# Opening pair of layer-0 attention passes: new order of key-tile steps and a direct on-chip load of the second pass's rows

A Trainium2 kernel in raw Bass, reviewed for correctness before it was run.

## The reference

~~~python
import numpy as np
import jax
import jax.numpy as jnp
def _softmax(x, axis=-1):
    return jax.nn.softmax(x, axis=axis)
def _gelu(x):
    return jax.nn.gelu(x, approximate=True)
def _silu(x):
    return jax.nn.silu(x)
def _sigmoid(x):
    return jax.nn.sigmoid(x)
def _layernorm(x, axis=-1, eps=1e-05):
    m = jnp.mean(x, axis=axis, keepdims=True)
    v = jnp.var(x, axis=axis, keepdims=True)
    return (x - m) / jnp.sqrt(v + eps)
def _scatter_add(tgt, idx, src, axis=0):
    return tgt.at[idx].add(src)
def _segment_sum(src, seg, n):
    return jax.ops.segment_sum(src, seg, n)
kernel_name = 'mk_seq_postln_d2_jaxref_r8_2391ac'
def setup_inputs(seed: int=0):
    np.random.seed(seed)
    _w = jnp.asarray
    def _L0_attn_setup():
        import jax, jax.numpy as jnp
        import numpy as np
        B, N, C, H = (2, 256, 128, 16)
        D = C // H
        EPS = 1e-12
        def l2norm(t):
            n = jnp.linalg.norm(t, axis=-1, keepdims=True)
            return t / jnp.maximum(n, EPS)
        key = jax.random.key(seed)
        k1, k2, k3 = jax.random.split(key, 3)
        x = jax.random.normal(k1, (B, N, C), dtype=jnp.float32)
        qkv_w = jax.random.normal(k2, (3 * C, C), dtype=jnp.float32) * (1.0 / np.sqrt(C))
        temperature = jnp.ones((H, 1, 1), dtype=jnp.float32)
        proj_w = jax.random.normal(k3, (C, C), dtype=jnp.float32) * (1.0 / np.sqrt(C))
        proj_b = jnp.zeros((C,), dtype=jnp.float32)
        return {'x': x, 'qkv_w': qkv_w, 'temperature': temperature, 'proj_w': proj_w, 'proj_b': proj_b}
    _L0_attn_in = _L0_attn_setup()
    def _L0_ffn_setup():
        import jax, jax.numpy as jnp
        import numpy as np
        B, S, IN, OUT = (4, 1024, 128, 128)
        EPS = 1e-06
        def _xla_quantized_matmul(x2d, weight_q, weight_scale):
            amax = jnp.max(jnp.abs(x2d), axis=-1, keepdims=True)
            x_scale = jnp.maximum(amax, EPS) / 127.0
            x_q = jnp.clip(jnp.round(x2d / x_scale), -128, 127).astype(jnp.int8)
            acc = jax.lax.dot_general(x_q, weight_q, (((1,), (1,)), ((), ())), preferred_element_type=jnp.int32)
            return acc.astype(jnp.float32) * x_scale * weight_scale[None, :]
        key = jax.random.key(seed)
        k1, k2, k3, k4 = jax.random.split(key, 4)
        x = jax.random.normal(k1, (B, S, IN), dtype=jnp.float32)
        weight_q = jax.random.randint(k2, (OUT, IN), -128, 128, dtype=jnp.int32).astype(jnp.int8)
        weight_scale = jax.random.uniform(k3, (OUT,), dtype=jnp.float32, minval=0.001, maxval=0.01)
        bias = jax.random.normal(k4, (OUT,), dtype=jnp.float32) * 0.01
        return {'x': x, 'weight_q': weight_q, 'weight_scale': weight_scale, 'bias': bias}
    _L0_ffn_in = _L0_ffn_setup()
    def _L1_attn_setup():
        import math
        import jax, jax.numpy as jnp
        import numpy as np
        DIM = 128
        N_HEADS = 16
        HEAD_DIM = DIM // N_HEADS
        SEQ_LEN = 256
        BASE = 10000.0
        EPS = 1e-05
        def rope_cache(seq_len, dim):
            pos = jnp.arange(seq_len, dtype=jnp.float32)[:, None]
            di = jnp.arange(0, dim, 2, dtype=jnp.float32) / dim
            theta = pos * jnp.exp(-di * math.log(BASE))
            cos = jnp.repeat(jnp.cos(theta), 2, axis=1)
            sin = jnp.repeat(jnp.sin(theta), 2, axis=1)
            return (cos, sin)
        def rotate_half(x):
            x1 = x[..., ::2]
            x2 = x[..., 1::2]
            return jnp.concatenate((-x2, x1), axis=-1)
        def layernorm(x, gamma, beta):
            mu = jnp.mean(x, axis=-1, keepdims=True)
            var = jnp.var(x, axis=-1, keepdims=True)
            return (x - mu) * jax.lax.rsqrt(var + EPS) * gamma + beta
        key = jax.random.key(seed)
        ks = jax.random.split(key, 7)
        s = 1.0 / math.sqrt(DIM)
        return {'x': jax.random.normal(ks[0], (2, SEQ_LEN, DIM), dtype=jnp.float32), 'Wq': jax.random.normal(ks[1], (DIM, DIM), dtype=jnp.float32) * s, 'Wk': jax.random.normal(ks[2], (DIM, DIM), dtype=jnp.float32) * s, 'Wv': jax.random.normal(ks[3], (DIM, DIM), dtype=jnp.float32) * s, 'q_gamma': jnp.ones((HEAD_DIM,), jnp.float32), 'q_beta': jnp.zeros((HEAD_DIM,), jnp.float32), 'k_gamma': jnp.ones((HEAD_DIM,), jnp.float32), 'k_beta': jnp.zeros((HEAD_DIM,), jnp.float32), 'Wo': jax.random.normal(ks[4], (DIM, DIM), dtype=jnp.float32) * s, 'bo': jnp.zeros((DIM,), jnp.float32)}
    _L1_attn_in = _L1_attn_setup()
    def _L1_ffn_setup():
        import jax, jax.numpy as jnp
        import numpy as np
        DIM = 128
        HIDDEN = 384
        SCALE = 1.0 / 127.0
        def _dequant(w_int, dtype):
            return w_int.astype(dtype) * jnp.asarray(SCALE, dtype)
        key = jax.random.key(seed)
        k_x, k_g, k_u, k_d = jax.random.split(key, 4)
        x = jax.random.normal(k_x, (4, 256, DIM), dtype=jnp.float32)
        w_gate = jax.random.randint(k_g, (HIDDEN, DIM), -127, 128, dtype=jnp.int32)
        w_up = jax.random.randint(k_u, (HIDDEN, DIM), -127, 128, dtype=jnp.int32)
        w_down = jax.random.randint(k_d, (DIM, HIDDEN), -127, 128, dtype=jnp.int32)
        return {'x': x, 'w_gate': w_gate, 'w_up': w_up, 'w_down': w_down}
    _L1_ffn_in = _L1_ffn_setup()
    _d = {'L0_attn_x': _L0_attn_in['x'], 'L0_attn_qkv_w': _L0_attn_in['qkv_w'], 'L0_attn_temperature': _L0_attn_in['temperature'], 'L0_attn_proj_w': _L0_attn_in['proj_w'], 'L0_attn_proj_b': _L0_attn_in['proj_b'], 'L0_ffn_weight_q': _L0_ffn_in['weight_q'], 'L0_ffn_weight_scale': _L0_ffn_in['weight_scale'], 'L0_ffn_bias': _L0_ffn_in['bias'], 'L1_attn_Wq': _L1_attn_in['Wq'], 'L1_attn_Wk': _L1_attn_in['Wk'], 'L1_attn_Wv': _L1_attn_in['Wv'], 'L1_attn_q_gamma': _L1_attn_in['q_gamma'], 'L1_attn_q_beta': _L1_attn_in['q_beta'], 'L1_attn_k_gamma': _L1_attn_in['k_gamma'], 'L1_attn_k_beta': _L1_attn_in['k_beta'], 'L1_attn_Wo': _L1_attn_in['Wo'], 'L1_attn_bo': _L1_attn_in['bo'], 'L1_ffn_w_gate': _L1_ffn_in['w_gate'], 'L1_ffn_w_up': _L1_ffn_in['w_up'], 'L1_ffn_w_down': _L1_ffn_in['w_down']}
    _x0 = _d['L0_attn_x']
    _d['L0_attn_x'] = jax.random.normal(jax.random.fold_in(jax.random.key(seed), 1), (4, 1024, 128), dtype=_x0.dtype)
    del _x0
    return _d
def reference(L0_attn_x, L0_attn_qkv_w, L0_attn_temperature, L0_attn_proj_w, L0_attn_proj_b, L0_ffn_weight_q, L0_ffn_weight_scale, L0_ffn_bias, L1_attn_Wq, L1_attn_Wk, L1_attn_Wv, L1_attn_q_gamma, L1_attn_q_beta, L1_attn_k_gamma, L1_attn_k_beta, L1_attn_Wo, L1_attn_bo, L1_ffn_w_gate, L1_ffn_w_up, L1_ffn_w_down):
    def _L0_attn_ref(x, qkv_w, temperature, proj_w, proj_b):
        import jax, jax.numpy as jnp
        import numpy as np
        B, N, C, H = (2, 256, 128, 16)
        D = C // H
        EPS = 1e-12
        def l2norm(t):
            n = jnp.linalg.norm(t, axis=-1, keepdims=True)
            return t / jnp.maximum(n, EPS)
        b, n, c = x.shape
        qkv = jnp.einsum('bnc,fc->bnf', x, qkv_w)
        q, k, v = jnp.split(qkv, 3, axis=-1)
        q = l2norm(q)
        k = l2norm(k)
        q = q.reshape(b, n, H, D).transpose(0, 2, 1, 3)
        k = k.reshape(b, n, H, D).transpose(0, 2, 1, 3)
        v = v.reshape(b, n, H, D).transpose(0, 2, 1, 3)
        scale = 1.0 / np.sqrt(D)
        q = q * scale
        k = k * scale
        attn = jnp.einsum('bhnd,bhkd->bhnk', q, k)
        attn = attn / temperature
        attn = jax.nn.softmax(attn, axis=-1)
        out = jnp.einsum('bhnk,bhkd->bhnd', attn, v)
        out = out.transpose(0, 2, 1, 3).reshape(b, n, c)
        out = jnp.einsum('bnc,oc->bno', out, proj_w) + proj_b
        return out
    def _L0_ffn_ref(x, weight_q, weight_scale, bias):
        import jax, jax.numpy as jnp
        import numpy as np
        B, S, IN, OUT = (4, 1024, 128, 128)
        EPS = 1e-06
        def _xla_quantized_matmul(x2d, weight_q, weight_scale):
            amax = jnp.max(jnp.abs(x2d), axis=-1, keepdims=True)
            x_scale = jnp.maximum(amax, EPS) / 127.0
            x_q = jnp.clip(jnp.round(x2d / x_scale), -128, 127).astype(jnp.int8)
            acc = jax.lax.dot_general(x_q, weight_q, (((1,), (1,)), ((), ())), preferred_element_type=jnp.int32)
            return acc.astype(jnp.float32) * x_scale * weight_scale[None, :]
        orig_shape = x.shape
        x2d = x.reshape(-1, orig_shape[-1])
        out = _xla_quantized_matmul(x2d, weight_q, weight_scale)
        out = out.reshape(*orig_shape[:-1], out.shape[-1])
        out = out + bias
        return out
    def _L1_attn_ref(x, Wq, Wk, Wv, q_gamma, q_beta, k_gamma, k_beta, Wo, bo):
        import math
        import jax, jax.numpy as jnp
        import numpy as np
        DIM = 128
        N_HEADS = 16
        HEAD_DIM = DIM // N_HEADS
        SEQ_LEN = 256
        BASE = 10000.0
        EPS = 1e-05
        def rope_cache(seq_len, dim):
            pos = jnp.arange(seq_len, dtype=jnp.float32)[:, None]
            di = jnp.arange(0, dim, 2, dtype=jnp.float32) / dim
            theta = pos * jnp.exp(-di * math.log(BASE))
            cos = jnp.repeat(jnp.cos(theta), 2, axis=1)
            sin = jnp.repeat(jnp.sin(theta), 2, axis=1)
            return (cos, sin)
        def rotate_half(x):
            x1 = x[..., ::2]
            x2 = x[..., 1::2]
            return jnp.concatenate((-x2, x1), axis=-1)
        def layernorm(x, gamma, beta):
            mu = jnp.mean(x, axis=-1, keepdims=True)
            var = jnp.var(x, axis=-1, keepdims=True)
            return (x - mu) * jax.lax.rsqrt(var + EPS) * gamma + beta
        B, S, D = x.shape
        H, hd = (N_HEADS, HEAD_DIM)
        q = (x @ Wq.T).reshape(B, S, H, hd).transpose(0, 2, 1, 3)
        k = (x @ Wk.T).reshape(B, S, H, hd).transpose(0, 2, 1, 3)
        v = (x @ Wv.T).reshape(B, S, H, hd).transpose(0, 2, 1, 3)
        q = layernorm(q, q_gamma, q_beta)
        k = layernorm(k, k_gamma, k_beta)
        cos, sin = rope_cache(S, hd)
        cos = cos[None, None]
        sin = sin[None, None]
        q = q * cos + rotate_half(q) * sin
        k = k * cos + rotate_half(k) * sin
        scale = 1.0 / math.sqrt(hd)
        scores = scale * jnp.einsum('bhqd,bhkd->bhqk', q, k)
        mask = jnp.tril(jnp.ones((S, S), dtype=bool))
        scores = jnp.where(mask, scores, -jnp.inf)
        attn = jax.nn.softmax(scores, axis=-1)
        out = jnp.einsum('bhqk,bhkd->bhqd', attn, v)
        out = out.transpose(0, 2, 1, 3).reshape(B, S, D)
        return out @ Wo.T + bo
    def _L1_ffn_ref(x, w_gate, w_up, w_down):
        import jax, jax.numpy as jnp
        import numpy as np
        DIM = 128
        HIDDEN = 384
        SCALE = 1.0 / 127.0
        def _dequant(w_int, dtype):
            return w_int.astype(dtype) * jnp.asarray(SCALE, dtype)
        wg = _dequant(w_gate, x.dtype)
        wu = _dequant(w_up, x.dtype)
        wd = _dequant(w_down, x.dtype)
        gate = jnp.einsum('bsd,hd->bsh', x, wg)
        up = jnp.einsum('bsd,hd->bsh', x, wu)
        h = jax.nn.silu(gate) * up
        return jnp.einsum('bsh,dh->bsd', h, wd)
    x = L0_attn_x
    x = _layernorm(x + _L0_attn_ref(x, L0_attn_qkv_w, L0_attn_temperature, L0_attn_proj_w, L0_attn_proj_b), axis=-1)
    x = _layernorm(x + _L0_ffn_ref(x, L0_ffn_weight_q, L0_ffn_weight_scale, L0_ffn_bias), axis=-1)
    x = _layernorm(x + _L1_attn_ref(x, L1_attn_Wq, L1_attn_Wk, L1_attn_Wv, L1_attn_q_gamma, L1_attn_q_beta, L1_attn_k_gamma, L1_attn_k_beta, L1_attn_Wo, L1_attn_bo), axis=-1)
    x = _layernorm(x + _L1_ffn_ref(x, L1_ffn_w_gate, L1_ffn_w_up, L1_ffn_w_down), axis=-1)
    return x
_drawn_inputs = setup_inputs
def setup_inputs(seed=0):
    import zlib
    import numpy as np
    out = dict(_drawn_inputs(seed))
    spreads = {'L0_attn_temperature': (1.0, 0.6),
     'L0_attn_proj_b': (0.0, 0.1),
     'L1_attn_q_gamma': (1.0, 0.2),
     'L1_attn_q_beta': (0.0, 0.706),
     'L1_attn_k_gamma': (1.0, 0.6),
     'L1_attn_k_beta': (0.0, 0.695),
     'L1_attn_bo': (0.0, 0.1)}
    factors = {'L0_ffn_bias': 8.0}
    for name, (base, spread) in spreads.items():
        noise = np.random.default_rng([zlib.crc32(name.encode()), seed]).standard_normal(out[name].shape)
        drawn = base * np.exp(spread * noise) if base else spread * noise
        out[name] = jnp.asarray(drawn.astype(out[name].dtype))
    for name, factor in factors.items():
        out[name] = (out[name] * factor).astype(out[name].dtype)
    return out
~~~

## The kernel before

This version passed the check below.

Parts that the change does not touch are left out, as marked.

~~~python
from contextlib import ExitStack
import numpy as np
import concourse.bass as bass
from concourse import mybir
ALU = mybir.AluOpType
ACT = mybir.ActivationFunctionType
AX = mybir.AxisListType
F32 = mybir.dt.float32
F32R = mybir.dt.float32r
BF16 = mybir.dt.bfloat16
I32 = mybir.dt.int32
I8 = mybir.dt.int8
P = 128
B, S, C = 4, 1024, 128
H, D = 16, 8
GH = 4
GB = H // GH
HR = P // GH
SR = HR // 2
HALF = 512
NH2 = S // HALF
KT = S // P
TC = HALF // P
NCH = B * S // HALF
HID = 384
NJ = HID // P
PARTS = 2
PRODUCTS = PARTS * PARTS
SLOTS = 3
PS = 8
KB = 4
VB = 4
BK = HALF // 32
ACC, SIDE = 6, 7
LN_EPS = 1e-5
MAGIC = float(3 << 22)
RSQRT_SEED = 0x5F1FFFF9
RSQRT_STEP = 0.703952253
BOUND = 60.0
MARGIN = 1.01
NR = GH * TC
CHUNKS = [(0, 0), (0, 1), (0, 2), (0, 3), (1, 0), (0, 4), (1, 1), (0, 5),
          (1, 2), (0, 6), (1, 3), (0, 7), (1, 4), (1, 5), (1, 6), (1, 7)]
PASSES = [(layer, c // NH2, c % NH2, g) for layer, c in CHUNKS for g in range(GB)]
NP = len(PASSES)
def keys_of(layer, qh):
    return HALF * (qh + 1) if layer else S
def pair_steps(p):
    layer, b, qh, g = PASSES[p]
    a, z = p, p + 1
    if not layer:
        kts = [[(x, kt)] for x in (a, z) for kt in range(KT)]
    elif qh:
        one = lambda x: [[(x, 0)], [(x, 1)], [(x, 5), (x, 7)], [(x, 2)], [(x, 4)], [(x, 3)]]
        kts = one(a) + [[(a, 6), (z, 6)]] + one(z)
    else:
        one = lambda x: [[(x, 0)], [(x, 1), (x, 3)]]
        kts = one(a) + [[(a, 2), (z, 2)]] + one(z)
    out = []
    for group in kts:
        tiles, at = [], 0
        for x, kt in group:
            lo = max(kt * P - qh * HALF, 0) if layer else 0
            tiles.append((x, kt, lo, at, HALF - lo))
            at += HALF - lo
        out.append((tuple(tiles), at, layer == 1 and group[0][1] * P >= qh * HALF))
    return out
STEPS = []
for p_ in range(0, NP, 2):
    for tiles_, w_, m_ in pair_steps(p_):
        STEPS.append([tiles_[0][0], tiles_, w_, m_])
NS = len(STEPS)
HOLDS = [[s for s in range(NS) if p_ in [x[0] for x in STEPS[s][1]]] for p_ in range(NP)]
FIRST, LAST_STEP = [x[0] for x in HOLDS], [x[-1] for x in HOLDS]
STEPS = [(*x, FIRST[x[0]] == s, LAST_STEP[x[0]] == s) for s, x in enumerate(STEPS)]
MASKED = [2 * sum(x[3] for x in STEPS[:s + 1]) for s in range(NS)]
# ... lines 77 to 80 left out
LN_UNITS = [("dve", n, 0) for n in ("ln_stats", "ln_aggr", "ln_rs1", "ln_rs2", "ln_out")]
QKT = [("pe", "qkT", 1), ("pe", "qkT", 0)]
PREP = [("pe", "qkv", t) for t in range(TC)] + \
       [("dve", n, 0) for n in ("square", "norms", "rs1", "rs2", "scale")] + QKT
MID = LN_UNITS + \
# ... lines 86 to 90 left out
LAST = LN_UNITS + [("pe", "normT", 0)] + \
# ... lines 92 to 94 left out
CONSTS = [("dve", "weights", 0), ("dve", "centre", 0), ("dve", "rot", 0), ("dve", "rot", 1)]
UNITS = {"prep": PREP, "mid": MID, "last": LAST, "consts": CONSTS}
# ... lines 97 to 100 left out
TANH_AT = 2
def ends_pair(s):
    return STEPS[s][5] and STEPS[s][0] % 2 == 1
PE_US = {"qkT": 0.6, "normT": 0.6, "qkv": 0.9, "proj": 1.15, "xqT": 0.4, "ffn": 0.4, "gate": 0.7, "up": 0.7, "down": 0.95}
READ_US = {"qkT": 1.5, "normT": 0.65, "qkv": 0.6, "proj": 0.75, "xqT": 0.45, "ffn": 1.2, "gate": 0.75, "up": 1.5, "down": 0.35}
DVE_US = {"ln_stats": 0.9, "ln_aggr": 0.8, "ln_out": 1.2, "ln_out_x": 1.2, "ln_out_y": 1.2, "amax": 1.2, "quant": 1.0,
# ... lines 107 to 109 left out
SMALL_OPS = {"ln_rs1": 4, "ln_rs2": 4, "rs1": 5, "rs2": 4}
# ... lines 111 to 118 left out
FIRST_KEYS = [("prep", 1, "pe", "qkT", 1), ("prep", 1, "dve", "scale_q", 0), ("prep", 1, "pe", "qkT", 0)]
BRANCHED = 7
# ... lines 121 to 232 left out
SLACK, LATE, OVER, TURN_BY, END, FREE, AHEAD, GAIN = 0.2, 1.5, 1.6, 1.6, 60, 3, 0.0, -0.2
SIDE_ORDER, JOBS, FRONT, BETWEEN = side_order()
LEFT = [(j["name"], j["c"], *u) for j in JOBS for u in j["left"]]
LEFT_DOWN = [x[4] for x in LEFT if x[2] == "pe"]
LEFT = [x for x in LEFT if x[2] != "pe"]
LEFT_FIRST = max(len(LEFT) - 3, 0)
# ... lines 239 to 247 left out
FILL = number_fills()
# ... lines 249 to 266 left out
class Chain:
    def __init__(self, eng, sem):
        self.eng, self.sem, self.n = eng, sem, 0
    def step(self, ins):
# ... lines 271 to 273 left out
    def need(self):
        self.eng.wait_ge(self.sem, self.n)
    def link(self, ins):
        self.step(ins)
# ... lines 278 to 291 left out
def program(nc, a, ctx):
    sb = lambda n, s, d: ctx.enter_context(nc.sbuf_tensor(n, s, d))
    sem = lambda n: ctx.enter_context(nc.semaphore(n))
    parts_dram = nc.dram_tensor("parts_scratch", (2, 2, B, GB * P, S), F32, kind="Internal").ap()
    shift_dram = nc.dram_tensor("shift_scratch", (GH * PARTS, HALF), F32, kind="Internal").ap()
# ... lines 297 to 313 left out
    ident_b = sb("ident_b", [P, P], BF16)
    q_st = sb("q_st", [P, KB, HALF], F32R)
    k_st = sb("k_st", [P, KB, S], F32R)
    v_st = sb("v_st", [P, VB, KT, GH, HR], F32)
    probs = sb("probs", [P, PS, 2, HALF], F32)
    sums_t = sb("sums_t", [P, HALF], F32)
# ... lines 320 to 325 left out
    row_max = sb("row_max", [P, GH, TC], F32)
    shift_parts = sb("shift_parts", [P, 4, GH, PARTS, TC], F32R)
    shiftT = sb("shiftT", [GH * PARTS * TC, P], F32)
    shift_st = sb("shift_st", [P, 2, HALF], F32R)
    ones_st = sb("ones_st", [P, P], F32R)
    xT = sb("xT", [P, 2, HALF], F32)
    th_end = [xT[:, n, :] for n in range(2)]
    warm = sb("warm", [P, HALF], BF16)
    job = {}
    for name in ("prep", "mid"):
        job[name] = {
            "qkv": sb(f"{name}_qkv", [P, TC, 3 * C], F32),
            "qk": sb(f"{name}_qk", [P, TC, 2 * C], F32), "st": sb(f"{name}_st", [P, 3, TC * 32], F32),
            "part": sb(f"{name}_part", [P, 2, PARTS, HALF], F32R),
        }
    tok = {}
    for name in ("mid", "last"):
# ... lines 343 to 346 left out
        }
    job["prep"]["sq"] = job["prep"]["qk"]
    job["mid"]["sq"] = tok["mid"]["both"][:].rearrange("p a t c -> p (a t c)").rearrange("p (t c) -> p t c", t=TC)
    yT = sb("yT", [P, HALF], F32)
    squares = attn[:, 0:C]
    yTp = sb("yTp", [P, PARTS, HALF], F32R)
    cst = sb("cst", [P, 3, 2 * H], F32)
    yo = sb("yo", [P, TC, C], F32)
# ... lines 355 to 359 left out
    gate_sb = sb("gate_sb", [P, 2, HALF], F32)
    ps = ctx.enter_context(nc.psum_tensor("ps", [P, 8, HALF], F32))
    acc, side = ps[:, ACC, :], ps[:, SIDE, :]
    head_bank = {1: ps[:, TC, :], 0: ps[:, TC + 1, :]}
    side_b = side.bitcast(BF16)[:, 0:HALF]
    def slot(k):
        q = k % SLOTS
        return ps[:, 2 * q:2 * q + 2, :]
    w_in, small_in, late_in = sem("w_in"), sem("small_in"), sem("late_in")
    x_first_in, x_rest_in, head_copied = sem("x_first_in"), sem("x_rest_in"), sem("head_copied")
    pool_consts, flags_made, late_consts = sem("pool_consts"), sem("flags_made"), sem("late_consts")
    rows_in = [sem(f"rows_in{n}") for n in range(KB)]
    more_rows_in = sem("more_rows_in")
    v_in, more_v_in = sem("v_in"), sem("more_v_in")
    scores_ready = sem("scores_ready")
    probs_ready = sem("probs_ready")
    masked = sem("masked")
    sums_ready = sem("sums_ready")
    sums_turned = sem("sums_turned")
    side_filled, side_read = sem("side_filled"), sem("side_read")
    x_in = [sem(f"x_in{n}") for n in range(2)]
    warm_ready, head_qkv, norms_ready = sem("warm_ready"), sem("head_qkv"), sem("norms_ready")
    tcol_made, head_high = sem("tcol_made"), sem("head_high")
    head_turned, end_filled, h_ready, end_down = sem("head_turned"), sem("end_filled"), sem("h_ready"), sem("end_down")
    end_attn, end_proj, end_norm, end_turned = sem("end_attn"), sem("end_proj"), sem("end_norm"), sem("end_turned")
    end_high, end_low = sem("end_high"), sem("end_low")
    end_shift, end_norm_act, out_act = sem("end_shift"), sem("end_norm_act"), sem("out_act")
    left_filled, left_scaled = sem("left_filled"), sem("left_scaled")
    named = lambda what: {n: sem(f"{n}_{what}") for n in job}
    qkv_copied = named("qkv_copied")
    v_stored = named("v_stored")
    qk_ready = named("qk_ready")
    parts_ready = named("parts_ready")
    parts_out = {n: [sem(f"{n}_{x}_out") for x in ("q", "k")] for n in job}
    second_k_out = sem("second_k_out")
    own = {n: sem(f"{n}_own") for n in ("prep", "mid", "last", "turn")}
    xq_ready = sem("xq_ready")
    bias_added = sem("bias_added")
    attn_ready, norm_ready = sem("attn_ready"), {n: sem(f"{n}_norm") for n in tok}
    gate_copied, tanh_ready, out_ready, y_out = sem("gate_copied"), sem("tanh_ready"), sem("out_ready"), sem("y_out")
    row_scores, row_read, shift_made = sem("row_scores"), sem("row_read"), sem("shift_made")
    shiftT_ps, shift_copied, shift_own = sem("shiftT_ps"), sem("shift_copied"), sem("shift_own")
    shift_out, shift_in = sem("shift_out"), sem("shift_in")
    POOL_CONSTS = 11
    WARM = (10, 4, 0, 22, 3)
    NLATE = 9
    layer_job = ("prep", "mid")
    buffers = lambda name, c: job["mid" if (name, c) == ("prep", 1) else name]
    PAIR = 2 * P
    pair = lambda h: slice(h * PAIR, (h + 1) * PAIR)
    tiles = lambda h: slice(2 * h, 2 * h + 2)
    PROJ_BANK, TURN_BANK, DOWN_BANKS = (2, 3), (4, 5), ((ACC, SIDE), (0, 1))
    HOLD = (9, 22 - 4 * len(LEFT_DOWN), 2, 6, 6)
    th_of = lambda j: th[:, 0, :] if j == 0 else th_end[j - 1]
    tiles_of = lambda c: slice((c % NH2) * TC, (c % NH2 + 1) * TC)
    def chunks_needed(layer, b, qh):
        return b * NH2 + (NH2 if layer == 0 else qh + 1)
    def first_rows(eng, u, dst, y):
        part = job["prep"]["part"][0:P // PRODUCTS, u, y % PARTS if u else y // PARTS, :]
        eng.dma_start(dst[y:P:PRODUCTS, 0, 0:HALF].bitcast(F32), part.bitcast(F32)).then_inc(rows_in[0], 16)
    def parts_sent(eng, name, u, n):
        pools = (name, u) == ("prep", 1) and n > 1
        eng.wait_ge(parts_out[name][u], 16 * PARTS * (n - pools))
        if pools:
            eng.wait_ge(second_k_out, 16 * PARTS)
    def send_parts(eng, name, c, u):
        eng.wait_ge(parts_ready[name], c * 2 + (2 - u))
        view = parts_dram[layer_job.index(name), u, c // NH2].rearrange("(r y) s -> r y s", y=PRODUCTS)
        for p in range(PARTS):
            y = slice(p, PRODUCTS, PARTS) if u else slice(p * PARTS, (p + 1) * PARTS)
            eng.dma_start(view[:, y, (c % NH2) * HALF:(c % NH2 + 1) * HALF],
                         bc(buffers(name, c)["part"][:, u, p, :].bitcast(F32).unsqueeze(1), [P, PARTS, HALF])
                         ).then_inc(second_k_out if (name, c, u) == ("prep", 1, 1) else parts_out[name][u], 16)
    block = ctx.enter_context(nc.Block())
    @block.sync
    def _(sp):
        def load_x(c):
            if c >= 2:
                sp.wait_ge(qkv_copied["prep"], c - 1)
            sp.dma_start(xT[:, c % 2, :], a["xT"][:, c * HALF:(c + 1) * HALF]).then_inc(x_in[c % 2], 16)
        def rows(p, u, dst, cols, done):
            layer, b, qh, g = PASSES[p]
            sp.dma_start(dst.bitcast(F32), parts_dram[layer, u, b, g * P:(g + 1) * P, cols]).then_inc(done, 16)
        def load_rows(p):
            layer, b, qh, g = PASSES[p]
            for u in range(2):
                parts_sent(sp, layer_job[layer], u, 1 if p == 1 and u == 0 else chunks_needed(layer, b, qh))
            if p >= KB:
                sp.wait_ge(scores_ready, 2 * (LAST_STEP[p - KB] + 1))
            keys = keys_of(layer, qh)
            rows(p, 1, k_st[:, p % KB, 0:keys], slice(0, keys), rows_in[p % KB])
            rows(p, 0, q_st[:, p % KB, :], slice(qh * HALF, (qh + 1) * HALF), rows_in[p % KB])
        def store_parts(name, c, u):
            send_parts(sp, name, c, u)
        def store_out(c):
            if c == NCH - 1:
                for h in range(2):
                    sp.wait_ge(*((out_act, 1) if h else (out_ready, c + 1)))
                    sp.dma_start(a["out"][c * HALF + h * PAIR:c * HALF + (h + 1) * PAIR, :].rearrange("(t p) c -> p t c", p=P),
                                 yo[:, tiles(h), :]).then_inc(y_out, 16)
                return
            sp.wait_ge(out_ready, c + 1)
            sp.dma_start(a["out"][c * HALF:(c + 1) * HALF, :].rearrange("(t p) c -> p t c", p=P), yo[:]).then_inc(y_out, 16)
        load_x(0)
        load_x(1)
        for dst, src in ((w_qkv[1], a["w1_qkv"]),
                         (w_out[:, 0, :], a["w0_proj"]), (w_out[:, 1, :], a["w1_out"]),
                         (w_ffn8[:], a["w0_ffn"]), (w_hid_i[:, 0, :], a["w_gate"]),
                         (w_hid_i[:, 1, :], a["w_up"]),
                         (w_hid_i[:, 2, :].rearrange("p (j c) -> p j c", j=NJ),
                          a["w_down"].rearrange("(j p) c -> p j c", p=P)),
                         (vecs[:].rearrange("p n c -> p (n c)"), a["vecs"].partition_broadcast(P)),
                         (rope[:].rearrange("p t a d -> p t (a d)"), a["rope"].rearrange("(t p) a -> p t a", p=P))):
            sp.dma_start(dst, src).then_inc(late_in, 16)
        load_x(2)
        for u, dst in ((1, k_st), (0, q_st)):
            sp.wait_ge(parts_ready["prep"], 2 - u)
            for y in range(PRODUCTS // 2):
                first_rows(sp, u, dst, y)
        store_parts("prep", 0, 1)
        store_parts("prep", 0, 0)
        sp.wait_ge(flags_made, 1)
        far_scores = sp.value_load(far_any[0:1, 0:1], min_val=0, max_val=1)
        sp.wait_ge(parts_ready["prep"], 3)
        for y in range(PRODUCTS):
            sp.dma_start(k_st[y:P:PRODUCTS, 0, HALF:S].bitcast(F32),
                         job["mid"]["part"][0:P // PRODUCTS, 1, y % PARTS, :].bitcast(F32)).then_inc(more_rows_in, 16)
        load_rows(1)
        store_parts("prep", 1, 0)
        def shift_rows(p):
            sp.wait_ge(shift_copied, p + 1)
            sp.dma_start(shift_dram.rearrange("r (t q) -> (r t) q", q=P), shiftT[:]).then_inc(shift_out, 16)
            sp.wait_ge(shift_out, p * 16 + 16)
            for h in range(GH):
                sp.dma_start(shift_st[h * HR:h * HR + PARTS, p % 2, :].bitcast(F32),
                             shift_dram[h * PARTS:(h + 1) * PARTS, :]).then_inc(shift_in, 16)
        todo = [(first_slot(p), 0, "shifts", p, None) for p in range(NP)]
        for p in range(2, NP):
            layer, b, qh, g = PASSES[p]
            parts = [slot_of(layer_job[layer], c, "qkT", 0) for c in range(chunks_needed(layer, b, qh))]
            todo.append((*max([(LAST_STEP[p - KB] - 1, 0) if p >= KB else (1, 3)] + [(s + 1, 3) for s in parts]), "rows", p, None))
        todo += [(10 + 2 * c, 5, "x_all", c, None) for c in range(NCH)]
        for c in range(3, NCH):
            todo.append((slot_of("prep", c - 1, "qkv", TC - 1) + 1, 2, "x", c, None))
        for name in job:
            for c in range(2 if name == "prep" else 0, NCH):
                for u in (1, 0):
# ... lines 507 to 509 left out
        todo.sort(key=lambda x: x[:2])
        def steps(shifted):
            for _, _, what, n, u in todo:
                if what == "shifts":
                    if shifted:
                        shift_rows(n)
                elif what == "rows":
                    load_rows(n)
                elif what == "x_all":
                    sp.dma_start(x_all[:, n, :, :], a["x"][n * HALF:(n + 1) * HALF, :]
                                 .rearrange("(t p) c -> p t c", p=P)).then_inc(x_rest_in if n else x_first_in, 16)
                elif what == "x":
# ... lines 522 to 524 left out
                else:
                    store_parts(what, n, u)
        with sp.If(far_scores > 0):
            steps(True)
        with sp.Else():
            steps(False)
        sp.wait_ge(y_out, 16 * (NCH + 1))
        for name in job:
            for u in range(2):
                parts_sent(sp, name, u, NCH)
    @block.gpsimd
    def _(pool):
# ... lines 537 to 552 left out
        def load_v(p):
            layer, b, qh, g = PASSES[p]
            if p >= VB:
                pool.wait_ge(sums_ready, LAST_STEP[p - VB] + 1)
            pool.wait_ge(v_stored[layer_job[layer]], chunks_needed(layer, b, qh))
            copy_v(p, slice(0, keys_of(layer, qh) // P)).then_inc(v_in, 1)
        def add_bias(p):
            layer, b, qh, g = PASSES[p]
# ... lines 561 to 581 left out
        pool.wait_ge(pool_consts, 4)
        copy_v(0, slice(0, TC)).then_inc(v_in, 1)
        store_v("prep", 1)
        pool.wait_ge(v_stored["prep"], 2)
        copy_v(0, slice(TC, KT)).then_inc(more_v_in, 1)
        g_.memset(v_st[:, 1:VB], 0.0).then_inc(pool_consts, 1)
        g_.memset(future[:], 0.0).then_inc(pool_consts, 1)
# ... lines 589 to 599 left out
        for p in range(1, NP):
            layer, b, qh, g = PASSES[p]
            got = [slot_of(layer_job[layer], c, "qkv", TC - 1) for c in range(chunks_needed(layer, b, qh))]
            todo.append((max([LAST_STEP[p - VB] + 3 if p >= VB else 0] + [s + 1 for s in got]), 2, "load", p))
        for name in job:
            for c in range(2 if name == "prep" else 0, NCH):
                todo.append((slot_of(name, c, "qkv", TC - 1) + 1, 1, name, c))
# ... lines 607 to 618 left out
    def _(act):
        def tanh(c, j):
            act.wait_ge(gate_copied, c * NJ + j + 1)
            nc.scalar.activation(th[:, j % 2, :], gate_sb[:, j % 2, :], ACT.Tanh, scale=0.5 / 127).then_inc(tanh_ready, 1)
        def head():
            act.dma_start(w_cols[:, 0:3 * C + 1], a["w0_qkv"]).then_inc(w_in, 16)
            act.dma_start(small[:], a["small"].partition_broadcast(P)).then_inc(small_in, 16)
            def square(c, t):
                for u in range(2):
                    done = 2 * (c * TC + t) + u
                    if done:
                        act.wait_ge(norms_ready, done)
                    nc.scalar.activation(squares, ps[:, c * TC + t, u * C:(u + 1) * C], ACT.Square,
                                         accum_out=buffers("prep", c)["st"][:, 0, 2 * t + u:2 * t + u + 1]).then_inc(norms_ready, 1)
            for t in range(TC):
                act.wait_ge(head_qkv, t + 1)
                square(0, t)
            nc.scalar.activation(v_all[:, 0, 0, tiles_of(0), :], ps[:, 0:TC, 2 * C:3 * C], ACT.Copy).then_inc(qkv_copied["prep"], 1)
            for t in range(TC):
                if t == TC - 1:
                    act.wait_ge(tcol_made, 1)
                    act.wait_ge(head_turned, 2)
                    nc.scalar.activation(job["prep"]["part"][:, 0, 0, :], head_bank[0], ACT.Copy, scale=tcol).then_inc(head_high, 1)
                act.wait_ge(head_qkv, TC + t + 1)
                square(1, t)
                nc.scalar.activation(buffers("prep", 1)["qkv"][:, t, :], ps[:, TC + t, 0:3 * C], ACT.Copy).then_inc(
                    head_copied if t < TC - 1 else qkv_copied["prep"], 1)
            for u, dst in ((1, k_st), (0, q_st)):
                act.wait_ge(parts_ready["prep"], 2 - u)
                for y in range(PRODUCTS // 2, PRODUCTS):
                    first_rows(act, u, dst, y)
        head()
        for s in range(NS):
            p, tiles_, w, m, first, last = STEPS[s]
            for pr in range(2):
                k = 2 * s + pr
                if pr == 0 and s >= PS // 2:
                    act.wait_ge(sums_ready, s - PS // 2 + 1)
                act.wait_ge(scores_ready, k + 1)
                nc.scalar.activation(probs[:, k % PS, :, 0:w], slot(k)[:, :, 0:w], ACT.Exp).then_inc(probs_ready, 1)
            for name, c, e, what, j in SIDE_ORDER[s - TANH_AT] if s >= TANH_AT else []:
                if what == "gate":
                    tanh(c, j)
        for s in range(NS, NS + TANH_AT + 1):
            for name, c, e, what, j in SIDE_ORDER[s - TANH_AT]:
                if what == "gate":
                    tanh(c, j)
        def scaled(t, dst, src):
            return nc.scalar.activation(dst[:, t, :], src[:, t, :], ACT.Identity,
                                        bias=tok["last"]["st"][:, 3, t:t + 1], scale=tok["last"]["st"][:, 2, t:t + 1])
        act.wait_ge(end_shift, 1)
        for t in range(2, TC):
            scaled(t, tok["last"]["y1"], x_all[:, NCH - 1]).then_inc(end_norm_act, 1)
        for h in range(2):
            act.wait_ge(end_turned, h + 1)
            nc.scalar.activation(yTp[:, 0, pair(h)], ps[:, TURN_BANK[h], 0:PAIR], ACT.Copy).then_inc(end_high, 1)
        for j in range(NJ):
            act.wait_ge(end_filled, 2 * j + 1)
            nc.scalar.activation(th_of(j), ps[:, 2 * j, :], ACT.Tanh, scale=0.5 / 127).then_inc(tanh_ready, 1)
        if LEFT:
            act.wait_ge(left_scaled, 1)
            act.wait_ge(y_out, 16 * (NCH - 2))
            for t in range(TC):
                op = nc.scalar.activation(yo[:, t, :], tok["mid"]["y2"][:, t, :], ACT.Identity,
                                          bias=tok["mid"]["st"][:, 3, t:t + 1], scale=tok["mid"]["st"][:, 2, t:t + 1])
            op.then_inc(out_ready, 1)
        act.wait_ge(end_shift, 2)
        act.wait_ge(y_out, 16 * (NCH - 1))
        for t in range(2, TC):
            op = scaled(t, yo, tok["last"]["y2"])
        op.then_inc(out_act, 1)
    @block.tensor
    def _(pe):
        mm, tp = nc.tensor.matmul, nc.tensor.transpose
        def turn4(src, dst, idn):
            for t in range(TC):
                last_ = tp(dst[:, t * P:(t + 1) * P], src(t), idn[:])
            return last_
        def hold(n):
            for _ in range(n):
                mm(ps[:, 0, :], warm[:, 0:P], warm[:], start=True, stop=True)
        def quarters(dst, src, w, first=True, last=True):
            for n in range(P // HR):
                row = slice(n * HR, (n + 1) * HR)
                last_ = mm(dst[row, :], src[:, row], w, start=first, stop=last)
            return last_
        def down(k):
# ... lines 706 to 709 left out
        def end():
# ... lines 711 to 733 left out
            for u in range(2):
                part(u, 0, 0)
            pe.wait_ge(end_low, 2)
            for u in range(2):
                part(u, 0, 1).then_inc(end_filled, 1)
            for j in range(1, NJ):
                for u in range(2):
                    part(u, j, 0)
                    part(u, j, 1).then_inc(end_filled, 1)
            for j in range(NJ):
                pe.wait_ge(h_ready, j + 1)
# ... lines 745 to 752 left out
        def stage(name, c, what, k):
# ... lines 754 to 779 left out
                last_ = turn4(lambda t: buffers(name, c)["qk"][:, t, k * C:(k + 1) * C], side, ident)
            elif what in ("gate", "up"):
                for n in range(PARTS):
                    last_ = mm(side, w_hid[:, 0 if what == "gate" else 1, k * P:(k + 1) * P], yTp[:, n, :],
                               start=(n == 0), stop=(n == PARTS - 1))
            elif what == "down":
                last_ = down(k)
            last_.then_inc(side_filled, 1)
        def scores(k, shifted):
            s, tiles_ = k // 2, STEPS[k // 2][1]
            for p in dict.fromkeys(x[0] for x in tiles_):
                if k % 2 == 0 and FIRST[p] == s:
                    pe.wait_ge(rows_in[p % KB], 32 * (p // KB + 1) + (32 * PRODUCTS - 32 if p % KB == 0 else 0))
                    if shifted:
                        shifts(p)
            if k % 2 == 0 and tiles_[0][0:2] == (0, TC):
                pe.wait_ge(more_rows_in, 16 * PRODUCTS)
            if k >= SLOTS:
                pe.wait_ge(probs_ready, k - SLOTS + 1)
            for p, kt, lo, at, n in tiles_:
                for e in range(2):
                    h = k % 2 * 2 + e
                    row = slice(h * HR, (h + 1) * HR)
                    last_ = mm(slot(k)[:, e, at:at + n], k_st[row, p % KB, kt * P:(kt + 1) * P],
                               q_st[row, p % KB, lo:HALF], start=True, stop=not shifted)
                    if shifted:
                        row = slice(h * HR, h * HR + PARTS)
                        last_ = mm(slot(k)[:, e, at:at + n], ones_st[row, :], shift_st[row, p % 2, lo:HALF], start=False, stop=True)
            last_.then_inc(scores_ready, 1)
        def sums(s):
            _, tiles_, w, m, _, _ = STEPS[s]
            for p in dict.fromkeys(x[0] for x in tiles_):
                if FIRST[p] == s:
                    pe.wait_ge(v_in, p + 1)
                    if p and p % 2 == 0:
                        pe.wait_ge(sums_turned, p // 2)
            if tiles_[0][0:2] == (0, TC):
                pe.wait_ge(more_v_in, 1)
            if m:
                pe.wait_ge(masked, MASKED[s])
            else:
                pe.wait_ge(probs_ready, 2 * s + 2)
            for x, (p, kt, lo, at, n) in enumerate(tiles_):
                for h in range(GH):
                    last_ = mm(acc[HR * h:HR * (h + 1), lo:HALF], v_st[:, p % VB, kt, h, :],
                               probs[:, (2 * s + h // 2) % PS, h % 2, at:at + n], start=FIRST[p] == s and p % 2 == 0 and x == 0,
                               stop=LAST_STEP[p] == s and p % 2 == 1 and x == len(tiles_) - 1, skip_group_check=True)
            last_.then_inc(sums_ready, 1)
        def shifts(p):
            layer, b, qh, g = PASSES[p]
            k = 2 * FIRST[p]
            if k:
                pe.wait_ge(probs_ready, k)
            if p == 0:
                pe.wait_ge(more_rows_in, 16 * PRODUCTS)
                pe.wait_ge(pool_consts, POOL_CONSTS + 1)
            for r in range(NR):
                h, t = divmod(r, TC)
                if p * NR + r >= 2:
                    pe.wait_ge(row_read, p * NR + r - 1)
                keys = qh * HALF + (t + 1) * P if layer else S
                row = slice(h * HR, (h + 1) * HR)
                for kh in range(-(-keys // HALF)):
                    w = min(HALF, keys - kh * HALF)
                    last_ = mm(ps[:, 2 * (r % 2) + kh, 0:w], q_st[row, p % KB, t * P:(t + 1) * P],
                               k_st[row, p % KB, kh * HALF:kh * HALF + w], start=True, stop=True)
                last_.then_inc(row_scores, 1)
            pe.wait_ge(shift_made, p + 1)
            tp(ps[:, 4, 0:P], shift_parts[:].bitcast(F32).rearrange("p z h a t -> p (z h a t)"), ident[:]).then_inc(shiftT_ps, 1)
            pe.wait_ge(shift_in, 64 * (p + 1))
        def keep_warm(n, bank):
            for _ in range(n):
                mm(ps[:, bank, :], warm[:, 0:P], warm[:], start=True, stop=True)
        pe.wait_ge(warm_ready, 1)
        keep_warm(WARM[0], SIDE)
        pe.wait_ge(w_in, 16)
        for c in range(2):
# ... lines 857 to 861 left out
        for u in (1, 0):
            pe.wait_ge(head_copied, 2 - u)
            keep_warm(WARM[2 - u], TC + 1 - u)
            pe.wait_ge(qk_ready["prep"], 2 - u)
            turn4(lambda t: job["prep"]["qk"][:, t, u * C:(u + 1) * C], head_bank[u], ident).then_inc(head_turned, 1)
        pe.wait_ge(qkv_copied["prep"], 1)
        keep_warm(WARM[3], 0)
        pe.wait_ge(qkv_copied["prep"], 2)
        pe.wait_ge(flags_made, 1)
        far_scores = pe.value_load(far_any[0:1, 0:1], min_val=0, max_val=1)
        def steps(shifted):
            if shifted:
                for name, c, e, what, k in FIRST_KEYS:
                    if e == "pe":
                        stage(name, c, what, k)
            pe.wait_ge(parts_ready["prep"], 2)
            for k in range(SLOTS):
                scores(k, shifted)
            if not shifted:
                stage("prep", 1, "qkT", 1)
            for s in range(NS + 1):
                for k in (2 * s + 3, 2 * s + 4):
                    if k < 2 * NS:
                        scores(k, shifted)
                    if k % 2 and s in BETWEEN:
                        sums(s - 1)
                if s < 2 and not shifted:
                    keep_warm(WARM[4], ACC)
                if s and s not in FRONT and s not in BETWEEN:
                    sums(s - 1)
                for name, c, e, what, k in SIDE_ORDER[s]:
                    if e == "pe" and (name, c, e, what, k) != FIRST_KEYS[0] and \
                            not (shifted and (name, c, e, what, k) in FIRST_KEYS):
                        stage(name, c, what, k)
                if s in FRONT:
                    sums(s - 1)
            end()
        with pe.If(far_scores < 1):
            steps(False)
        with pe.Else():
            steps(True)
    @block.vector
    def _(dve):
# ... lines 905 to 932 left out
        def later_consts(what, k):
            ch = cc
            full, half = [P, KT, 2, D], [P, KT, 2, D // 2]
            by_pos = lambda n, j: gb[:, n, :, j].unsqueeze(1)
            turned_beta = job["mid"]["sq"][:, 0, 0:KT * 2 * D].rearrange("p (t u d) -> p t u d", t=KT, u=2)
            if what == "weights":
                dve.wait_ge(late_in, 16 * NLATE)
# ... lines 940 to 961 left out
        side_t = side.rearrange("p (t c) -> p t c", t=TC)
        def layernorm(name, what, src, dst):
            ch, s_, bn = chain[name], tok[name]["st"], tok[name]["bn"]
            if what == "ln_stats":
# ... lines 966 to 1141 left out
        def read(name, c, what, k):
# ... lines 1143 to 1167 left out
            elif what == "qkv":
                if k == 0 and c:
                    dve.wait_ge(v_stored[name], c)
                if k == 0 and (name, c) == ("mid", 0):
                    dve.wait_ge(v_stored["prep"], 2)
                v.tensor_copy(job[name]["qkv"][:, k, :], side[:, 0:3 * C]).then_inc(side_read, 1)
                if k == TC - 1:
                    got()
                    dve.sem_inc(qkv_copied[name], 1)
            elif what == "qkT":
                part, ch = buffers(name, c)["part"], chain[name]
                if k == 1 and c and (name, c) != ("prep", 1):
                    for u in range(2):
                        parts_sent(dve, name, u, c)
                if k == 1 and (name, c) == ("mid", 0):
                    for u in range(2):
                        parts_sent(dve, "prep", u, 2)
                    dve.wait_ge(more_rows_in, 16 * PRODUCTS)
                if k == 1 and (name, c) == ("prep", 2):
                    dve.wait_ge(rows_in[0], 32 * PRODUCTS)
                if name == "prep" and k == 0:
                    ch.link(ts(part[:, 0, 0, :], side, tcol, None, ALU.mult))
                    stt(out=part[:, 0, 1, :], in0=side, scalar=tcol, in1=part[:, 0, 0, :].bitcast(F32), op0=ALU.mult,
                        op1=ALU.subtract).then_inc(side_read, 1)
                else:
                    ch.link(v.tensor_copy(part[:, k, 0, :], side))
                    tt(part[:, k, 1, :], side, part[:, k, 0, :].bitcast(F32), ALU.subtract).then_inc(side_read, 1)
                got()
                dve.sem_inc(parts_ready[name], 1)
            elif what == "gate":
                v.tensor_copy(gate_sb[:, k % 2, :], side).then_inc(side_read, 1)
                got()
                dve.sem_inc(gate_copied, 1)
# ... lines 1201 to 1210 left out
        def shifts(p):
# ... lines 1212 to 1229 left out
            dve.wait_ge(shiftT_ps, p + 1)
            ch.link(v.tensor_copy(shiftT[:], ps[0:GH * PARTS * TC, 4, 0:P]))
            dve.sem_inc(shift_copied, 1)
        def units(items):
# ... lines 1234 to 1237 left out
        for c in range(2):
# ... lines 1239 to 1243 left out
            if c == 0:
                rows_norm("prep", c, "scale_q")
                part, ch = job["prep"]["part"], chain["prep"]
                dve.wait_ge(head_turned, 1)
                ch.link(v.tensor_copy(part[:, 1, 0, :], head_bank[1]))
# ... lines 1249 to 1255 left out
        far_scores = dve.value_load(far_any[0:1, 0:1], min_val=0, max_val=1)
        def steps(shifted):
            for s in range(NS + 1):
                if shifted:
# ... lines 1260 to 1283 left out
def kernel(**inputs):
# ... lines 1285 to 1303 left out
    a = {k: nc.dram_tensor("in_" + k, v.shape, mybir.dt.from_np(v.dtype), kind="ExternalInput").ap() for k, v in arrays.items()}
    a["out"] = nc.dram_tensor("out", (B * S, C), F32, kind="ExternalOutput").ap()
# ... lines 1306 to 1310 left out
~~~

## The change

The first two attention passes now take their key tiles in the order pass 0 first half, pass 1 first half, pass 0 second half, pass 1 second half, so more score work is available before chunk 1's keys are ready. To feed this, pass 1's queries and first-half keys are copied straight from chunk 0's SBUF parts, as pass 0's already are. Only pass 1's second-half keys go through the DRAM scratch, under a semaphore of their own. The filler matmuls that kept TensorE warm in the first two slots are dropped.

~~~diff
--- before.py
+++ after.py
@@ -49,8 +49,10 @@
     layer, b, qh, g = PASSES[p]
     a, z = p, p + 1
     if not layer:
         kts = [[(x, kt)] for x in (a, z) for kt in range(KT)]
+        if not p:
+            kts = [[(x, kt)] for n in range(2) for x in (a, z) for kt in range(n * TC, (n + 1) * TC)]
     elif qh:
         one = lambda x: [[(x, 0)], [(x, 1)], [(x, 5), (x, 7)], [(x, 2)], [(x, 4)], [(x, 3)]]
         kts = one(a) + [[(a, 6), (z, 6)]] + one(z)
     else:
@@ -368,9 +370,9 @@
     w_in, small_in, late_in = sem("w_in"), sem("small_in"), sem("late_in")
     x_first_in, x_rest_in, head_copied = sem("x_first_in"), sem("x_rest_in"), sem("head_copied")
     pool_consts, flags_made, late_consts = sem("pool_consts"), sem("flags_made"), sem("late_consts")
     rows_in = [sem(f"rows_in{n}") for n in range(KB)]
-    more_rows_in = sem("more_rows_in")
+    more_rows_in, second_rows_in = sem("more_rows_in"), sem("second_rows_in")
     v_in, more_v_in = sem("v_in"), sem("more_v_in")
     scores_ready = sem("scores_ready")
     probs_ready = sem("probs_ready")
     masked = sem("masked")
@@ -400,9 +402,9 @@
     row_scores, row_read, shift_made = sem("row_scores"), sem("row_read"), sem("shift_made")
     shiftT_ps, shift_copied, shift_own = sem("shiftT_ps"), sem("shift_copied"), sem("shift_own")
     shift_out, shift_in = sem("shift_out"), sem("shift_in")
     POOL_CONSTS = 11
-    WARM = (10, 4, 0, 22, 3)
+    WARM = (10, 4, 0, 22)
     NLATE = 9
     layer_job = ("prep", "mid")
     buffers = lambda name, c: job["mid" if (name, c) == ("prep", 1) else name]
     PAIR = 2 * P
@@ -413,11 +415,11 @@
     th_of = lambda j: th[:, 0, :] if j == 0 else th_end[j - 1]
     tiles_of = lambda c: slice((c % NH2) * TC, (c % NH2 + 1) * TC)
     def chunks_needed(layer, b, qh):
         return b * NH2 + (NH2 if layer == 0 else qh + 1)
-    def first_rows(eng, u, dst, y):
-        part = job["prep"]["part"][0:P // PRODUCTS, u, y % PARTS if u else y // PARTS, :]
-        eng.dma_start(dst[y:P:PRODUCTS, 0, 0:HALF].bitcast(F32), part.bitcast(F32)).then_inc(rows_in[0], 16)
+    def first_rows(eng, p, u, dst, y):
+        part = job["prep"]["part"][p * HR:(p + 1) * HR, u, y % PARTS if u else y // PARTS, :]
+        eng.dma_start(dst[y:P:PRODUCTS, p, 0:HALF].bitcast(F32), part.bitcast(F32)).then_inc(rows_in[p], 16)
     def parts_sent(eng, name, u, n):
         pools = (name, u) == ("prep", 1) and n > 1
         eng.wait_ge(parts_out[name][u], 16 * PARTS * (n - pools))
         if pools:
@@ -442,9 +444,9 @@
             sp.dma_start(dst.bitcast(F32), parts_dram[layer, u, b, g * P:(g + 1) * P, cols]).then_inc(done, 16)
         def load_rows(p):
             layer, b, qh, g = PASSES[p]
             for u in range(2):
-                parts_sent(sp, layer_job[layer], u, 1 if p == 1 and u == 0 else chunks_needed(layer, b, qh))
+                parts_sent(sp, layer_job[layer], u, chunks_needed(layer, b, qh))
             if p >= KB:
                 sp.wait_ge(scores_ready, 2 * (LAST_STEP[p - KB] + 1))
             keys = keys_of(layer, qh)
             rows(p, 1, k_st[:, p % KB, 0:keys], slice(0, keys), rows_in[p % KB])
@@ -474,18 +476,22 @@
         load_x(2)
         for u, dst in ((1, k_st), (0, q_st)):
             sp.wait_ge(parts_ready["prep"], 2 - u)
             for y in range(PRODUCTS // 2):
-                first_rows(sp, u, dst, y)
-        store_parts("prep", 0, 1)
-        store_parts("prep", 0, 0)
+                first_rows(sp, 0, u, dst, y)
+        for u, dst in ((1, k_st), (0, q_st)):
+            for y in range(PRODUCTS):
+                first_rows(sp, 1, u, dst, y)
         sp.wait_ge(flags_made, 1)
         far_scores = sp.value_load(far_any[0:1, 0:1], min_val=0, max_val=1)
         sp.wait_ge(parts_ready["prep"], 3)
         for y in range(PRODUCTS):
             sp.dma_start(k_st[y:P:PRODUCTS, 0, HALF:S].bitcast(F32),
                          job["mid"]["part"][0:P // PRODUCTS, 1, y % PARTS, :].bitcast(F32)).then_inc(more_rows_in, 16)
-        load_rows(1)
+        store_parts("prep", 0, 1)
+        store_parts("prep", 0, 0)
+        parts_sent(sp, "prep", 1, 2)
+        rows(1, 1, k_st[:, 1, HALF:S], slice(HALF, S), second_rows_in)
         store_parts("prep", 1, 0)
         def shift_rows(p):
             sp.wait_ge(shift_copied, p + 1)
             sp.dma_start(shift_dram.rearrange("r (t q) -> (r t) q", q=P), shiftT[:]).then_inc(shift_out, 16)
@@ -645,9 +651,9 @@
                     head_copied if t < TC - 1 else qkv_copied["prep"], 1)
             for u, dst in ((1, k_st), (0, q_st)):
                 act.wait_ge(parts_ready["prep"], 2 - u)
                 for y in range(PRODUCTS // 2, PRODUCTS):
-                    first_rows(act, u, dst, y)
+                    first_rows(act, 0, u, dst, y)
         head()
         for s in range(NS):
             p, tiles_, w, m, first, last = STEPS[s]
             for pr in range(2):
@@ -788,13 +794,15 @@
         def scores(k, shifted):
             s, tiles_ = k // 2, STEPS[k // 2][1]
             for p in dict.fromkeys(x[0] for x in tiles_):
                 if k % 2 == 0 and FIRST[p] == s:
-                    pe.wait_ge(rows_in[p % KB], 32 * (p // KB + 1) + (32 * PRODUCTS - 32 if p % KB == 0 else 0))
+                    pe.wait_ge(rows_in[p % KB], 32 * (p // KB + 1) + (32 * PRODUCTS - 32 if p % KB < 2 else 0))
                     if shifted:
                         shifts(p)
             if k % 2 == 0 and tiles_[0][0:2] == (0, TC):
                 pe.wait_ge(more_rows_in, 16 * PRODUCTS)
+            if k % 2 == 0 and tiles_[0][0:2] == (1, TC):
+                pe.wait_ge(second_rows_in, 16)
             if k >= SLOTS:
                 pe.wait_ge(probs_ready, k - SLOTS + 1)
             for p, kt, lo, at, n in tiles_:
                 for e in range(2):
@@ -831,8 +839,11 @@
             if k:
                 pe.wait_ge(probs_ready, k)
             if p == 0:
                 pe.wait_ge(more_rows_in, 16 * PRODUCTS)
+            elif p == 1:
+                pe.wait_ge(second_rows_in, 16)
+            if p == 0:
                 pe.wait_ge(pool_consts, POOL_CONSTS + 1)
             for r in range(NR):
                 h, t = divmod(r, TC)
                 if p * NR + r >= 2:
@@ -884,10 +895,8 @@
                     if k < 2 * NS:
                         scores(k, shifted)
                     if k % 2 and s in BETWEEN:
                         sums(s - 1)
-                if s < 2 and not shifted:
-                    keep_warm(WARM[4], ACC)
                 if s and s not in FRONT and s not in BETWEEN:
                     sums(s - 1)
                 for name, c, e, what, k in SIDE_ORDER[s]:
                     if e == "pe" and (name, c, e, what, k) != FIRST_KEYS[0] and \
@@ -1184,8 +1193,9 @@
                         parts_sent(dve, "prep", u, 2)
                     dve.wait_ge(more_rows_in, 16 * PRODUCTS)
                 if k == 1 and (name, c) == ("prep", 2):
                     dve.wait_ge(rows_in[0], 32 * PRODUCTS)
+                    dve.wait_ge(rows_in[1], 32 * PRODUCTS)
                 if name == "prep" and k == 0:
                     ch.link(ts(part[:, 0, 0, :], side, tcol, None, ALU.mult))
                     stt(out=part[:, 0, 1, :], in0=side, scalar=tcol, in1=part[:, 0, 0, :].bitcast(F32), op0=ALU.mult,
                         op1=ALU.subtract).then_inc(side_read, 1)
~~~

## The check

The check is the build for the chip, then a run in the instruction-level simulator with its race detector on. The run must end, and the outputs must be finite and agree with the reference within bounds. The ways it can end:

A. it passes
B. a data race: two accesses to the same memory (SBUF, PSUM or DRAM) that nothing orders, a PSUM bank conflict among them
C. a semaphore race: a wait that different increments can meet, or an increment or clear that is not ordered with a wait and can change what the wait sees
D. deadlock or hang: instructions wait on each other for ever, whether the build finds the cycle, the simulator stops, or the run times out
E. NaN or inf turns up in an output or on the way
F. wrong values: finite, but they differ from the reference by more than the check allows
G. a read of memory that was never written or still holds another tile's data, or an access out of bounds
H. the build refuses the kernel: no space, an operand or instruction that the hardware rules do not allow, or a check of the builder such as low-precision accumulation
I. the chip stops the program with an error

## The review, before the run

**Step tables.** For p = 0 the steps become pass 0 kt 0–3 (steps 0–3), pass 1 kt 0–3 (4–7), pass 0 kt 4–7 (8–11) and pass 1 kt 4–7 (12–15). So FIRST = 0, 4 and LAST_STEP = 11, 15; pass 2 still starts at 16. `ends_pair` is true at 15 and false at 11, because `STEPS[11][0]` is even. Widths and the total step count do not change.

**ACC bank.** `start` is true only at step 0 (`FIRST[p] == s and p % 2 == 0`), once per quadrant, over all 512 columns. `stop` is at step 15. A pair already accumulated both passes into one bank, so interleaving them only reorders the additions. The deleted `keep_warm(WARM[4], ACC)` was overwritten by that start, so nothing depended on it. No visible line still indexes `WARM[4]`.

**Row layout.** The DRAM route puts channel r, product y at row 4r + y, and pass g reads rows 128g to 128g + 127. `first_rows` copies `part[p * HR:(p + 1) * HR]` to `dst[y:P:PRODUCTS, p, 0:HALF]`. For p = 1 this is channels 32–63 at rows 4(r − 32) + y, the same placement. The part choice, `y % PARTS` for keys and `y // PARTS` for queries, agrees with `send_parts`.

**rows_in counts.** Pass 1 gets 2 × 4 DMAs × 16 = 128 on `rows_in[1]`, and the wait is 32 + 96 = 128. Pass 5 waits 160 = 128 + 32, and pass 61 waits 608 = 128 + 15 × 32. The second-half DMA uses `second_rows_in`, so it cannot make up for a missing one. Pass 5's increments follow `scores_ready` ≥ 32, which follows PE's wait for 128, so no wait can be met by the wrong increments.

**Second-half keys.** `parts_sent(sp, "prep", 1, 2)` asks for `parts_out["prep"][1]` ≥ 32 and `second_k_out` ≥ 32, so both halves are in DRAM before `rows(1, 1, ...)`. PE waits at tile (1, TC), which is k = 24. The shifted path reads all keys earlier and waits in `shifts(1)`.

**Source buffer reuse.** Prep's part buffer now has eight more DMA readers. It is next overwritten at ("prep", 2), where DVE waits for `rows_in[0]`, the new `rows_in[1]` at 128, and `parts_sent`. The k = 1 half runs first, so the wait covers both u. Chunk 1 lives in mid's buffer, whose guards still cover all its readers.

**Destination reuse.** Pass 4 waits for `scores_ready` ≥ 24 and `sums_ready` ≥ 12; pass 5 waits for 32 and 16. Both follow the new LAST_STEP. `shift_st` slots 0 and 1 stay separate until pass 2.

**Deadlock.** SP now delays chunk 0's stores until `parts_ready` ≥ 3. That value needs only PE's qkT stage and DVE's read into mid's buffer; the `parts_sent` wait there excludes ("prep", 1). The stores are issued before SP waits for them. Second-half rows are issued before SP blocks on `parts_ready` ≥ 4. SP's pass-4 load sits at slot 10, where PE issues k = 23, so the wait for 24 can be met. `sums(4)` now needs `v_in` ≥ 2 in slot 5. That needs `v_stored["prep"]` ≥ 2, which Pool already awaits in its opening sequence. `sums(8)` still waits for `more_v_in`.

**Shifted path.** Pass 1's shifts move to k = 8. They wait for `probs_ready` ≥ 8 before reusing the score banks. Chunk 1's keys are staged before the loop there.

**Least trusted.** The hidden scheduling code (`side_order`, `first_slot`) reads FIRST or LAST_STEP. An assumption there that pass 1 starts after pass 0 ends would show as a hang. The visible uses are all derived from the tables, and the second-key send was already required at the same place in SP's stream.

Chances: A 87%, B 3%, C 2%, D 4%, E 0.5%, F 1.5%, G 1%, H 0.5%, I 0.5%.

Forecast: A.

## The result

The version passed the check. It also gave the right result on a Trainium2 chip.

## Which parts matter

Each of these was run through the same check:

- the change without its part at lines 792 to 797 (from `pe.wait_ge(rows_in[p % KB], 32 * (p // KB + 1) + (32 * PRODUCTS - 32 i`) of the kernel before: failed with a semaphore race ("SemaphoreRace: PE (I-4405) waits for semaphore $110 rows_in1 >= 32, which can be met by SP (I-71) (incremented it to 16), SP (I-72) (incremented it to 32) and also by SP (I-77) (incremented it to 112), SP (I-78) (incremented it to 128): on hardware the wait may pass after either.")

## Why

The result settles that the version passes the check. One further run tests a single part of it; the other points below rest on the printed lines.

**The count on `rows_in[1]`.** Before the change, pass 1 loaded its rows with two DMAs, so PE waited for 32. Now `first_rows(sp, 1, u, dst, y)` runs for two values of `u` and four of `y`. That is eight DMAs of 16 each, or 128. The wait follows: `(32 * PRODUCTS - 32 if p % KB < 2 else 0)` gives 32 + 96 = 128 for p = 1.

The run without the part at lines 792 to 797 restores the old wait and fails: `rows_in1 >= 32` can be met by the DMAs that bring the semaphore to 16 and 32, "and also by" those that bring it to 112 and 128. The printed totals end at 128, which confirms the count of eight. The Trainium skill's page "DMA: Bandwidth & Descriptors" says that nothing orders DMAs across the engines. A count of 32 therefore does not say that any given one of the eight has landed, since increments of several can make it up; the full sum of 128 says that all have.

The later passes of that slot keep the offset. Pass 5 waits for 160 = 128 + 32. Its load first waits for `scores_ready` of 2 · 16 = 32, which PE reaches only after its own wait for 128.

**The second-half keys.** They are counted on `second_rows_in`. On `rows_in[1]` their 16 would have made nine DMAs (not run). PE waits at tile (1, TC), which is step 12, k = 24. The part left out above also held this wait, and the run stopped on `rows_in1`, so this wait was not tested alone.

On the DRAM side, `parts_sent(sp, "prep", 1, 2)` waits for 32 on `parts_out["prep"][1]` and 32 on `second_k_out` before the load is issued. Both chunks' keys are then in the scratch.

**The source buffer.** Eight more DMAs now read prep's part buffer. Chunk 2 overwrites it, and `dve.wait_ge(rows_in[1], 32 * PRODUCTS)` holds DVE until all eight are done. Without that line, `parts_sent` would wait only on the semaphores of the stores to DRAM. Whether the two would still be ordered was not run.

**The row buffers.** Pass 0 now ends at step 11 and pass 1 at step 15, with their steps interleaved. `HOLDS` derives `FIRST` and `LAST_STEP` from the step table, so pass 4 waits for `scores_ready` of 24 and pass 5 for 32. An end fixed at the old step 7 would have let pass 4 overwrite keys still needed in steps 8 to 11 (not run).

**The ACC bank.** For this pair the start flag falls only at step 0, in each quadrant, over all 512 columns, and the stop at step 15. The skill's page "PSUM — Partial Sum Buffer" says that a start clears the written-bits of the whole bank in the quadrants it writes. It then overwrites the elements that it writes, so a second start at step 4, again over all 512 columns, would have overwritten pass 0's partial sums (not run). The condition `p % 2 == 0` rules that out.

**What stays open.** PE takes one of two branches on `far_scores`, and nothing shown says which one the check ran. The moved shifts of pass 1, with their wait in `shifts(1)`, may not have been executed. The slot functions are left out above, so their use of the new order is shown only by the pass.

## On a chip

The version also gave the right result on a Trainium2 chip, so the values of that run are closed. A right result there does not show that every order of DMA completions is safe, since the skill's DMA page says DMAs on different engines are unordered; for that the race detector and the full-sum waits carry the weight. Whether the chip run took the shifted branch is not shown.

## The review in hindsight

The review forecast A, and that was right. The deciding step was the count in "rows_in counts": "Pass 1 gets 2 × 4 DMAs × 16 = 128 on `rows_in[1]`, and the wait is 32 + 96 = 128." The run without that part failed on exactly this semaphore, with the totals running up to 128.

The review also did not stop at the first pass. It checked pass 5 at 160 and pass 61 at 608, and it named what keeps pass 5's increments behind PE's wait for 128. Its remark that the second-half DMA "cannot make up for a missing one" holds, since that DMA has a semaphore of its own.

It named the left-out scheduling code as the place of least trust. That was fair, and the pass shows no fault there. It read the shifted path with care, but did not say that a single run may leave that branch unexecuted.

## What to carry to other kernels

When a change splits one transfer into several DMAs on a semaphore, recompute every wait on that semaphore, for the first pass and for all later ones that count on top of it. A wait below the full sum can be met by increments of different DMAs, as the run with the old count showed. List the new readers of the source buffer too, and find the wait that holds its next writer until they finish.
